# A change to a kernel

A Trainium2 kernel in raw Bass. Each change is traced through the code before it is run; then its result is given, and at the end why.

## The inputs

From the reference program:

~~~python
kernel_name = 'mk_macaron_d2_jaxref_r8_fcd4b0'
~~~

The reference program's inputs, by name, type and shape:

~~~text
L0_attn_x: float32 [16, 256, 128]
L0_attn_Wq: float32 [256, 128]
L0_attn_bq: float32 [256]
L0_attn_Wk: float32 [256, 128]
L0_attn_bk: float32 [256]
L0_attn_Wv: float32 [128, 128]
L0_attn_bv: float32 [128]
L0_attn_Wo: float32 [128, 128]
L0_attn_bo: float32 [128]
L0_attn_head_norm_w: float32 [16, 8]
L0_attn_lq1: float32 [16, 8]
L0_attn_lk1: float32 [16, 8]
L0_attn_lq2: float32 [16, 8]
L0_attn_lk2: float32 [16, 8]
L0_ffn_router_w: float32 [8, 128]
L0_ffn_experts_bias: float32 [8]
L0_ffn_w1: float32 [8, 128, 256]
L0_ffn_w3: float32 [8, 128, 256]
L0_ffn_w2: float32 [8, 256, 128]
L0_ffn_sw1: float32 [1, 128, 256]
L0_ffn_sw3: float32 [1, 128, 256]
L0_ffn_sw2: float32 [1, 256, 128]
L1_attn_q_w: float32 [128, 128]
L1_attn_k_w: float32 [128, 128]
L1_attn_v_w: float32 [128, 128]
L1_attn_o_w: float32 [128, 128]
L1_attn_cs_w1: float32 [32, 128]
L1_attn_cs_b1: float32 [32]
L1_attn_cs_w2: float32 [16, 32]
L1_attn_cs_b2: float32 [16]
L1_attn_decay_params: float32 [16, 8]
L1_ffn_ln_gamma: float32 [128]
L1_ffn_ln_beta: float32 [128]
L1_ffn_fc1_q: int32 [128, 512]
L1_ffn_fc1_scales: float32 [1, 512]
L1_ffn_fc1_bias: float32 [512]
L1_ffn_fc2_q: int32 [512, 128]
L1_ffn_fc2_scales: float32 [4, 128]
L1_ffn_fc2_bias: float32 [128]
~~~

## The kernel

This version passes the check below. Parts that the changes do not touch are left out, as marked.

~~~python
from contextlib import ExitStack
import numpy as np
import concourse.bass as bass
from concourse import mybir
F32 = mybir.dt.float32
F32R = mybir.dt.float32r
F16 = mybir.dt.float16
BF16 = mybir.dt.bfloat16
I32 = mybir.dt.int32
ALU = mybir.AluOpType
ACT = mybir.ActivationFunctionType
AX = mybir.AxisListType
P = 128
TG = 4
GN = TG * P
# ... lines 16 to 18 left out
SLOT = 256
# ... lines 20 to 28 left out
        self.engine, self.sem, self.n = engine, sem, 0
# ... lines 30 to 42 left out
    def sem(self, name):
        sem = self.nc.alloc_semaphore(f"{self.prefix}_{name}")
        self.sems.append(sem)
        return sem
# ... lines 47 to 50 left out
def wait_apart(engine, sem, value, made):
    if not isinstance(value, int):
        value = engine.compute_val(value)
        engine.wait_ge(made, 1)
    engine.wait_ge(sem, value)
class Steps:
    def __init__(self, engine, sem, per_round):
        self.engine, self.sem, self.per_round = engine, sem, per_round
    def begin(self, g):
        self.g, self.k = g, 0
    def __call__(self, instruction, apart=None):
# ... lines 62 to 70 left out
class ExpertWeights:
    def __init__(self, nc, ctx, w, tiles):
        self.w = w
        D, E = w["router_T"].shape
        NE, H = E + 1, w["w1"].shape[2]
        NC = H // P
        nm = Names(nc, ctx, "exp")
# ... lines 78 to 85 left out
        self.earlier = nm.sb("earlier", [P, P], F16)
# ... lines 87 to 100 left out
        self.before = nm.sb("before", [P, P], F32)
# ... lines 102 to 118 left out
def sorted_moe(nc, tag, x, ident, neghalf, made, ew, first_layer, fetched_here, x_in=None, later=None, deq=None, ahead=0, fetch=None, begin=None):
# ... lines 120 to 164 left out
    with ExitStack() as ctx:
        nm = Names(nc, ctx, tag)
# ... lines 167 to 247 left out
        xT_ready = nm.sem("xT_ready")
# ... lines 249 to 379 left out
        def _(a):
# ... lines 381 to 383 left out
            def normalise(g):
                a.wait_ge(shift_ready, g - ahead + 1)
                if g - ahead >= 2:
                    a.wait_ge(xn_lo, g - 1)
                for t in range(TG):
                    n = g * TG + t
                    last = nc.scalar.activation(xn[:, g % 2, t], x[:, n], ACT.Identity, bias=shift[:, n:n + 1], scale=rstd[:, n:n + 1])
                last.then_inc(xn_ready, 1)
# ... lines 392 to 407 left out
            def shared_high(g):
                for c in range(NC):
# ... lines 410 to 413 left out
                    nc.scalar.activation(h_hi[:, n % HR], h[:, c], ACT.Copy).then_inc(s_hi, 1)
# ... lines 415 to 419 left out
            def item_high(i):
# ... lines 421 to 423 left out
                nc.scalar.activation(h_hi[:, i % HR], h[:, i % 2], ACT.Copy).then_inc(hi_ready, 1)
            def keep_y(s):
# ... lines 426 to 429 left out
                nc.scalar.activation(y_sb[:, s % YR].rearrange("p j d -> p (j d)"), o_ps[:, i % 2, 0:J * P], ACT.Copy).then_inc(y_ready, 1)
            order = [E] + list(range(E)) if first_layer else []
            if begin:
                a.wait_ge(made, 1)
# ... lines 434 to 471 left out
        def _(dve):
# ... lines 473 to 560 left out
            def split_down(part):
                dve.wait_ge(down_in, 32)
                step(nc.vector.tensor_copy(ew.down_hi[:, part], down[:, part]))
                nc.vector.tensor_tensor(ew.down_lo[:, part], down[:, part], ew.down_hi[:, part], ALU.subtract).then_inc(down_split, 1)
# ... lines 565 to 594 left out
            def dequantize():
                q1, q2, s1, s2, cols = later.q1, later.q2, later.s1, later.s2, later.cols
# ... lines 597 to 599 left out
                nc.vector.tensor_scalar(w1g[:], w1[:], cols[:, 0:1], None, ALU.mult).then_inc(deq_own, 1)
# ... lines 601 to 606 left out
                nc.vector.tensor_tensor(deq.bias1[:], b_ps[:, 0:deq.NC], cols[:, 2:2 + deq.NC], ALU.add).then_inc(bias1_ready, 1)
# ... lines 608 to 757 left out
        def _(pe):
            def transpose_x(g):
                pe.wait_ge(xn_lo, g - ahead + 1)
                if g - ahead >= 2:
                    pe.wait_ge(xT_ready, g - 1)
# ... lines 763 to 767 left out
            def router_product(g):
                pe.wait_ge(xT_ready, g - ahead + 1)
                if g > ahead:
                    pe.wait_ge(rows_ready, sum(end <= g for _, end in BATCHES))
                for t in range(TG):
                    cols = slice(t * P, (t + 1) * P)
# ... lines 774 to 790 left out
            def shared_up(g):
                for c in range(NC):
                    n = g * NC + c
                    for which, ps, done in ((0, g_ps, s_g), (1, u_ps, s_u)):
                        if n >= 2:
                            pe.wait_ge(s_act if which == 0 else s_h, n - 1)
                        cols = slice(c * P, (c + 1) * P)
# ... lines 798 to 800 left out
            def shared_down(g):
# ... lines 802 to 804 left out
                for t in range(TG):
                    n = 0
                    cols = slice(t * P, (t + 1) * P)
# ... lines 808 to 859 left out
            def half_down(k):
# ... lines 861 to 863 left out
                for j in range(J):
                    n = 0
                    for c in range(NC):
                        cols = slice(c * SLOT + j * P, c * SLOT + (j + 1) * P)
# ... lines 868 to 872 left out
            def expert_down(s):
# ... lines 874 to 877 left out
                for j in range(J):
                    n = 0
                    for c in range(NC):
                        cols = slice(c * SLOT + j * P, c * SLOT + (j + 1) * P)
# ... lines 882 to 955 left out
        nm = Names(nc, ctx, "fetched")
# ... lines 957 to 960 left out
class DiffWeights:
    def __init__(self, nc, ctx, w):
        self.w = w
        nm = Names(nc, ctx, "later")
        D, QKV = w["wqkv"].shape
        HD = w["rope_cos"].shape[2]
# ... lines 967 to 988 left out
class LastWeights:
# ... lines 990 to 992 left out
        NF, (D, CS) = w["wv_f"].shape[0], w["cs_w1T"].shape
        nm = Names(nc, ctx, "last")
# ... lines 995 to 998 left out
        self.cols = nm.sb("cols", [P, 2 + F // P], F32)
# ... lines 1000 to 1008 left out
    def load(self, sp):
# ... lines 1010 to 1014 left out
        sp.dma_start(self.cols[:], w["ffn1_cols"]).then_inc(self.ffn_in, 16)
# ... lines 1016 to 1027 left out
        nm = Names(nc, ctx, "deq")
# ... lines 1029 to 1039 left out
        nm = Names(nc, ctx, "next")
# ... lines 1041 to 1051 left out
def quantized_ffn(nc, tag, x, ident, neghalf, made, w, out_tiles=None, stored=None, ew=None, fetch=None, following=None):
    NC = w.NC
    NG = x.shape[1] // TG - 1
    with ExitStack() as ctx:
        nm = Names(nc, ctx, tag)
# ... lines 1057 to 1139 left out
        def _(a):
            def high(g):
# ... lines 1142 to 1144 left out
                nc.scalar.activation(hT_hi[:, g % 2], t_ps[:], ACT.Copy).then_inc(hT_hi_ready, 1)
# ... lines 1146 to 1150 left out
            def keep_x(g):
                a.wait_ge(keep_ready, g + 1)
                a.wait_ge(hn_ready, g + 1)
                for t in range(TG):
                    xt = x[:, g * TG + t]
# ... lines 1156 to 1167 left out
        def _(dve):
# ... lines 1169 to 1201 left out
            def normalise(g):
                dve.wait_ge(r01_ready, g + 1)
                if g >= 1:
                    dve.wait_ge(hT_in_psum, g)
                for t in range(TG):
                    last = nc.vector.tensor_scalar(hn[:, t], x[:, g * TG + t], mv[:, g % 2, t, 0:1], r01[:, g % 2, t:t + 1],
                                                   ALU.subtract, ALU.mult)
                last.then_inc(hn_ready, 1)
# ... lines 1210 to 1277 left out
        def _(pe):
# ... lines 1279 to 1294 left out
            def down(g):
# ... lines 1296 to 1301 left out
                for t in range(TG):
                    cols = slice(t * P, (t + 1) * P)
# ... lines 1304 to 1316 left out
def diff_attention(nc, tag, x, ident, neghalf, made, later, ew, routed):
    HEADS, HD = 16, 8
    MAPS = 2 * HEADS
    CH = MAPS // 4
    S = 2 * P
# ... lines 1322 to 1327 left out
    QKV = 3 * MAPS * HD - MAPS * HD // 2
    QK = MAPS * HD
    PARTS = ((0, QK), (QK, QKV))
    LO = 32
    SCALE = HD ** -0.5
    PACK = 32
    USED = 3 * HD + 1
    LATE = P - USED + 1
# ... lines 1336 to 1341 stand in the diff
        nm = Names(nc, ctx, tag)
        qkv_bias, wo_bias, head_w, lam_in = later.qkv_bias, later.wo_bias, later.head_w, later.lam_in
        rope_cos, rope_sin = later.rope_cos, later.rope_sin
        wqkv_hi = nm.sb("wqkv_hi", [P, QKV], F16)
        wqkv_lo = nm.sb("wqkv_lo", [P, QKV], F16)
# ... lines 1347 to 1358 left out
        xT_hi = nm.sb("xT_hi", [P, S], F16)
        xT_lo = nm.sb("xT_lo", [P, S], F16)
        two_ones = nm.sb("two_ones", [P, P], F16)
        wo_rows = nm.sb("wo_rows", [P, P], F16)
        v_new = nm.sb("v_new", [P, 2, HEADS, HD], F32)
        v = nm.sb("v", [P, 2, 2, HEADS, PACK], F32)
        by_cos = nm.sb("by_cos", [P, 2, 2 * MAPS, HD], F32)
        by_sin = nm.sb("by_sin", [P, 2 * MAPS, HD], F32)
        rot = by_cos
# ... lines 1368 to 1388 left out
        on = osq
        onT = nm.sb("onT", [P, S], F32)
# ... lines 1391 to 1393 left out
        m_ps = nm.ps("m_ps", [P, 2, 512], F32)
# ... lines 1395 to 1397 left out
        if routed:
# ... lines 1399 to 1416 left out
            r_ps = m_ps[:, 1, 0:TG * E].rearrange("p (t e) -> p t e", e=E)
            c_ps = m_ps[:, 1, 0:(TG + 1) * E].rearrange("p (t e) -> p t e", e=E)
# ... lines 1419 to 1422 left out
        prepared = nm.sem("prepared")
# ... lines 1424 to 1431 left out
        rstd_ready = nm.sem("rstd_ready")
        xn_ready = nm.sem("xn_ready")
# ... lines 1434 to 1440 stand in the diff
        pack_hi = nm.sem("pack_hi")
        pack_lo = nm.sem("pack_lo")
# ... lines 1443 to 1449 left out
        peakT_ready = nm.sem("peakT_ready")
# ... lines 1451 to 1460 left out
        o_weighted = nm.sem("o_weighted")
# ... lines 1462 to 1468 left out
        onT_ready = nm.sem("onT_ready")
# ... lines 1470 to 1473 left out
        n_xn_ready = nm.sem("n_xn_ready")
# ... lines 1475 to 1502 left out
        def below(b, n):
            return isinstance(b, int) and b < n
# ... lines 1505 to 1510 left out
        def _(sp):
# ... lines 1512 to 1516 left out
            def spread_triangles(b):
                wait_apart(sp, packT_ready, b * 4 + 4, made)
# ... lines 1519 to 1525 left out
            def peaks(b, i):
                first, n, cols = ((0, CH, slice(P, S)), (0, CH // 2, slice(0, P)), (CH // 2, CH // 2, slice(0, P)))[i]
                sp.wait_ge(peakT_ready, b * 3 + i + 1)
                if i == 1:
                    sp.wait_ge(tri_ready, (b + 1) * 128)
                for c in range(n):
                    sp.dma_start(qT[USED - 1::PACK, b % 3, first + c, cols], peakT[i][4 * c:4 * c + 4]).then_inc(peaks_in[i], 16)
# ... lines 1533 to 1541 left out
            def keys(A, B, C, D, par):
# ... lines 1543 to 1546 left out
                for half in range(2):
# ... lines 1548 to 1550 left out
                    wait_apart(sp, packT_ready, A * 4 + (4 if half else 1), made)
                    if C is not None:
                        wait_apart(sp, st_ready, C * STEPS + HALF * (half + 1), made)
# ... lines 1554 to 1570 left out
        def _(pool):
# ... lines 1572 to 1594 left out
            def keep_v(b, par):
                new = v_new[:].rearrange("p j h d -> p (j h) d")
                to = v[:, par].rearrange("p j h w -> p (j h) w")
                nc.gpsimd.tensor_copy(to[:, :, HD + 1:2 * HD + 1], new)
                nc.gpsimd.tensor_tensor(v[:, par, :, :, 0:HD], v_new[:],
                                        branch[:].unsqueeze(1).unsqueeze(3).broadcast_to([P, 2, HEADS, HD]), ALU.mult).then_inc(v_ready, 1)
            scale_of(0)
            pool.wait_ge(packs_ready, 4)
            nc.gpsimd.memset(v[:, :, :, :, HD:HD + 1].rearrange("p a b c d -> p (a b c) d"), 1.0).then_inc(packs_ready, 1)
            nc.gpsimd.memset(k_pack[:, :, :, 3 * HD:3 * HD + 1].rearrange("p a b c -> p (a b) c"), 1.0).then_inc(packs_ready, 1)
# ... lines 1605 to 1609 left out
                nc.gpsimd.indirect_dma_start(
                    out=ew.xs, out_offset=bass.IndirectOffsetOnAxis(ap=ew.rows[:, k, g * TG + t:g * TG + t + 1], axis=0),
                    in_=ew.xh[:, g % 2, t], in_offset=None).then_inc(scattered[g % 2], 16)
            def turn(A, B, C, D, par):
                norms, routes, places, sends = groups(D)
                for u in range(STEPS):
                    if C is not None:
                        key, m0, n = unit(u)
                        wait_apart(pool, exp_ready, C * STEPS + u + 1, made)
# ... lines 1619 to 1625 stand in the diff
                        scatter(sends[0], sends[1] + SEND_AT[sends[2] - sends[1]].index(u))
                    if A is not None:
                        if u in (17, 18):
                            j = u - 17
                            wait_apart(pool, pack_hi, A * 4 + 3 + j, made)
                            nc.gpsimd.tensor_tensor(q_pack[:, j, :, HD:2 * HD], rot[:, j, 0:MAPS],
# ... lines 1632 to 1639 stand in the diff
                            nc.gpsimd.tensor_tensor(rot[:, j], by_cos[:, j], by_sin[:], ALU.add).then_inc(rot_ready, 1)
                    if B is not None and u == 4:
                        if D is not None:
# ... lines 1643 to 1651 stand in the diff
                            weigh_fetched(A)
                        if u in ADD_AT:
# ... lines 1654 to 1656 left out
        def _(a):
# ... lines 1658 to 1660 left out
            nc.scalar.activation(v[:].rearrange("p a b c d -> p (a b c d)"), zeros(4 * HEADS * PACK), ACT.Copy, scale=0.0).then_inc(packs_ready, 1)
            def normalise(g, tiles):
                if tiles[0] == 0:
                    a.wait_ge(n_shift_ready, g + 1)
                    if g >= 1:
                        a.wait_ge(n_lo, g)
                for t in tiles:
                    last = nc.scalar.activation(n_xn[:, t], x[:, g * TG + t], ACT.Identity, bias=n_shift[:, t:t + 1], scale=n_rstd[:, t:t + 1])
                last.then_inc(n_xn_ready, 1)
# ... lines 1670 to 1674 left out
            def keep_peaks(b, i):
                n = MAPS if i == 0 else MAPS // 2
                a.wait_ge(peakT_in_psum, b * 3 + i + 1)
                if not below(b, 1):
                    a.wait_ge(peaks_in[i], b * 4 * n)
                nc.scalar.activation(peakT[i], m16[1][0:n, 0:P], ACT.Copy).then_inc(peakT_ready, 1)
            def turn(A, B, C, D, par):
                norms, routes, places, sends = groups(D)
                for u in range(STEPS):
                    if B is not None and u == 17:
                        keep_peaks(B, 0)
                    if D is not None and u == 3:
                        a.wait_ge(pv_done, (D + 1) * PAIRS)
                        a.wait_ge(o_in_psum, D * 2 + 1)
                        nc.scalar.activation(oT[:, 0], ot_ps[:, 0], ACT.Copy).then_inc(oT_copied, 1)
                    if C is not None:
                        a.wait_ge(st_ready, C * STEPS + u + 1)
                        if not (below(C, 1) and u < RING):
# ... lines 1693 to 1696 left out
                        if u == 14:
                            a.wait_ge(pv_done, C * PAIRS + PAIRS // 2)
                            if not below(C, 1):
# ... lines 1700 to 1709 stand in the diff
                    g = routes if u == 3 and places is None else norms if u == 21 and norms == routed - 1 else None
                    if g is not None:
                        a.wait_ge(n_xT_in_psum, g + 1)
                        nc.scalar.activation(ew.xT[:, g].rearrange("p a n -> p (a n)"), m16[1], ACT.Copy).then_inc(n_xT_ready, 1)
                    if D is not None:
                        if u == 8:
                            guess_rms(D)
                        if u == 13:
                            a.wait_ge(onT_in_psum, D + 1)
                            nc.scalar.activation(onT[:], m_ps[:, 0, 0:S], ACT.Copy).then_inc(onT_ready, 1)
                    if A is not None:
                        if u == 2:
                            a.wait_ge(xT_in_psum, A + 1)
                            nc.scalar.activation(xT_hi[:], m_ps[:, 0, 0:S], ACT.Copy, bias=1.0).then_inc(xT_hi_ready, 1)
                        if u == 4 and below(A, 2):
                            nc.scalar.activation(k_one[:, par].rearrange("p r c s -> p (r c s)").bitcast(F32), zeros(2 * CH * S),
                                                 ACT.Copy, scale=0.0).then_inc(packs_ready, 1)
# ... lines 1727 to 1745 stand in the diff
                                    a.wait_ge(packs_ready, 6)
                                else:
                                    a.wait_ge(packT_in_psum, A * 4)
                            src = rot[:, j, MAPS:].unsqueeze(2).broadcast_to([P, MAPS, 2, HD])
                            dst = k_pack[:, j, :, 0:2 * HD].rearrange("p m (r d) -> p m r d", d=HD)
                            nc.scalar.activation(dst, src, ACT.Copy).then_inc(pack_hi, 1)
                        if u == 15:
                            a.wait_ge(packT_in_psum, A * 4 + 1)
                            if not below(A, 1):
# ... lines 1755 to 1757 left out
                            nc.scalar.activation(kT[:, 0:4], m16[0].rearrange("p (c q) -> p c q", q=S),
                                                 ACT.Copy).then_inc(packT_ready, 1)
                        if u in (20, 21):
                            j = u - 20
                            a.wait_ge(packT_in_psum, A * 4 + 2 + j)
                            nc.scalar.activation(qT[:, A % 3, :, j * P:(j + 1) * P], m16[1 - j].rearrange("p (c q) -> p c q", q=P),
                                                 ACT.Copy).then_inc(packT_ready, 1)
                    if B is not None and u == 22:
                        keep_peaks(B, 1)
                    if A is not None and u == 23:
                        a.wait_ge(packT_in_psum, A * 4 + 4)
                        nc.scalar.activation(kT[:, 4:8], m16[0].rearrange("p (c q) -> p c q", q=S),
                                             ACT.Copy).then_inc(packT_ready, 1)
            turns(a, turn)
        @block.vector
        def _(dve):
# ... lines 1774 to 1791 left out
            def fold_bias():
# ... lines 1793 to 1800 left out
                nc.vector.tensor_tensor(wqkv_lo[:], folded, wqkv_hi[:], ALU.subtract).then_inc(prepared, 1)
# ... lines 1802 to 1804 left out
            def prepare_packs():
# ... lines 1806 to 1809 left out
                nc.vector.tensor_copy(ident_h[:], ident[:]).then_inc(prepared, 1)
            def prepare_branch():
# ... lines 1812 to 1823 left out
                nc.vector.tensor_scalar(branch[:], branch[:], -LAMBDA_INIT, None, ALU.add).then_inc(prepared, 1)
# ... lines 1825 to 1830 left out
            def weigh(b, half):
# ... lines 1832 to 1834 left out
                d_step(nc.vector.reciprocal(inv[:], m_ps[:].rearrange("p j (m w) -> p j m w", w=PACK)[:, :, :, HD]))
                cols = m_ps[:].rearrange("p j (h w) -> p (j h) w", w=2 * PACK)[:, :, HD + 1:2 * PACK - HD - 1]
                om = cols.rearrange("p a (r c) -> p a r c", r=2)[:, :, :, 0:HD]
                nc.vector.tensor_tensor(weighted[:].rearrange("p j h r d -> p (j h) r d"), om,
                                        inv[:].rearrange("p j (h r) -> p (j h) r", r=2).unsqueeze(3).broadcast_to([P, HEADS, 2, HD]),
                                        ALU.mult).then_inc(o_weighted, 1)
            def combine(b, half):
                dve.wait_ge(o_weighted, b * 2 + half + 1)
                heads = slice(8 * half, 8 * half + 8)
# ... lines 1844 to 1848 left out
                nc.vector.tensor_scalar(ms[:, :, heads], ms[:, :, heads], 1.0 / HD, RMS_EPS, ALU.mult, ALU.add).then_inc(ms_ready, 1)
            def rotate(A, j):
                hf = HD // 2
                if not below(A, 1):
# ... lines 1853 to 1865 stand in the diff
                last.then_inc(rope_taken, 1)
            own = Counted(dve, n_own)
            flat = "p t e -> p (t e)"
            def norm_part(g, u):
# ... lines 1870 to 1874 left out
                if u == 2:
                    own.settle()
                    for t in range(TG):
                        last = nc.vector.bn_aggr(n_mv[:, t], n_stats[:, t])
# ... lines 1879 to 1885 stand in the diff
                    dve.wait_ge(n_hi, g + 1)
                    nc.vector.tensor_copy(n_words[:, g % 2, :, 1], ew.pair_row[:, g * TG:(g + 1) * TG])
# ... lines 1888 to 1977 left out
            def turn(A, B, C, D, par):
                norms, routes, places, sends = groups(D)
                for u in range(STEPS):
# ... lines 1981 to 1986 left out
                    if norms is not None:
                        norm_part(norms, u)
# ... lines 1989 to 1994 left out
                    if u == 14 and C is not None:
                        dve.wait_ge(pv_done, C * PAIRS + PAIRS // 2)
                        if not below(C, 1):
# ... lines 1998 to 2004 stand in the diff
                                                    ALU.mult).then_inc(on_ready, 1)
                    if ew and A is not None:
                        if u == 20 and 1 <= A < NB - 1:
                            dve.wait_ge(fetch_added, A * 2)
                    if A is not None:
                        if u == 20:
                            statistics(A + 1)
                        if u == 0:
# ... lines 2013 to 2017 left out
                            if below(A, 1):
                                fold_bias()
                        if u == 3:
                            dve.wait_ge(xT_hi_ready, A + 1)
                            nc.vector.scalar_tensor_tensor(xT_lo[:], m_ps[:, 0, 0:S], 1.0, xT_hi[:],
                                                           ALU.add, ALU.subtract).then_inc(xT_ready, 1)
                            if below(A, 1):
# ... lines 2025 to 2034 stand in the diff
                    if D is not None:
                        if u == 6:
# ... lines 2037 to 2039 left out
                        if u == 16:
                            dve.wait_ge(y_in_psum, D + 1)
                            xs = x[:, bass.ds(D * 2, 2)]
                            nc.vector.tensor_tensor(xs, xs, m_ps[:, 1, 0:S].rearrange("p (j d) -> p j d", d=P),
# ... lines 2044 to 2051 left out
        def _(pe):
            def scores(B, u, par):
                if below(B, 1) and u == 0:
                    pe.wait_ge(prepared, 3)
                if not (below(B, 1) and u < 2):
# ... lines 2057 to 2099 left out
            def values(b, pair, par):
                u = 2 * pair
                pe.wait_ge(prob_ready, b * STEPS + u + 2)
                if u == 0:
                    pe.wait_ge(v_ready, b + 1)
                    if not below(b, 1):
# ... lines 2106 to 2109 left out
                for part in ((1,) if key else (1, 0)):
                    for w in (u, u + 1):
                        _, m0, n = unit(w)
                        pr = prob[:, w % RING].rearrange("p (m q) -> p m q", m=n)
                        for i in range(n):
                            c, r = divmod((m0 + i) % 16, 4)
                            col = (c % 2) * S + part * P
                            src = pr[:, i, 0:P] if key else pr[:, i, part * P:(part + 1) * P]
                            last = nc.tensor.matmul(ot_ps[32 * r:32 * r + 32, c // 2, col:col + P],
                                                    v[:, par, key, (m0 + i) // 2], src,
                                                    start=bool(key) and c % 2 == 0, stop=not key, skip_group_check=True)
                last.then_inc(pv_done, 1)
# ... lines 2122 to 2128 stand in the diff
                pe.wait_ge(n_lo, g + 1)
                for part in range(2):
                    for t in range(TG):
                        c0 = part * GN + t * P
                        last = nc.tensor.transpose(m16[1][:, c0:c0 + P], ew.xh[:, g % 2, t, part * P:(part + 1) * P], ident_h[:])
                last.then_inc(n_xT_in_psum, 1)
            def router_product(g):
                pe.wait_ge(n_xT_ready, g + 1)
                for t in range(TG):
                    cols = slice(t * P, (t + 1) * P)
                    for i, (part, w) in enumerate(((0, ew.router_hi), (0, ew.router_lo), (1, ew.router_hi))):
                        last = nc.tensor.matmul(r_ps[:, t], ew.xT[:, g, part, cols], w[:], start=(i == 0), stop=(i == 2))
# ... lines 2141 to 2147 left out
                                            start=False, stop=(d == TG), skip_group_check=True)
                last.then_inc(ranks_in_psum, 1)
# ... lines 2150 to 2155 stand in the diff
                    if A is not None and B is None and u in FILL:
                        keep_busy(FILL[u])
# ... lines 2158 to 2167 left out
                    if u == 0 and C is not None:
                        pe.wait_ge(max_ready, (C + 1) * STEPS)
                        pe.wait_ge(peakT_ready, C * 3 + 2)
                        nc.tensor.transpose(m16[1][0:MAPS // 2, 0:P], peak[:, MAPS + MAPS // 2:], ident_h[:]).then_inc(peakT_in_psum, 1)
                    if u == 1 and A is not None:
                        pe.wait_ge(xn_ready, A + 1)
                        if not below(A, 1):
                            pe.wait_ge(packT_ready, A * 4)
                        for j in range(2):
                            last = nc.tensor.transpose(m_ps[:, 0, j * P:(j + 1) * P], xn[:, j], ident[:])
                        last.then_inc(xT_in_psum, 1)
                    if u == 2 and routes is not None and places is None:
                        pe.wait_ge(peakT_ready, C * 3 + 3)
                        transpose_x(routes)
                    if u == 2 and places is not None and routes is None:
                        pe.wait_ge(peakT_ready, C * 3 + 3)
                        ranks(places)
                    if norms is not None and norms == routed - 1:
                        if u == 20:
                            pe.wait_ge(o_weighted, C * 2 + 1)
                            transpose_x(norms)
                        if u == 22:
                            router_product(norms)
                    if u == 17 and B is not None:
                        if D is not None:
# ... lines 2193 to 2199 stand in the diff
                        b, half = (D, 1) if u == 5 else (C, 0)
                        pe.wait_ge(oT_copied, (b * 2 + half + 1) * 2)
                        if u == 5:
                            if A is not None:
                                pe.wait_ge(xT_ready, A + 1)
                            if C is not None:
                                pe.wait_ge(peakT_ready, C * 3 + 3)
# ... lines 2207 to 2212 left out
                            pe.wait_ge(o_weighted, D * 2 + 1)
                        else:
                            if D is not None:
                                pe.wait_ge(onT_ready, D + 1)
# ... lines 2217 to 2223 stand in the diff
                            if j and u == 17 and B is not None:
                                pe.wait_ge(peakT_ready, B * 3 + 1)
                            for c in range(4):
# ... lines 2227 to 2254 stand in the diff
                    if routes is not None and u == 13:
                        bank_free(A, D)
                        if places is None:
                            router_product(routes)
                        else:
                            ranks(routes)
                    if u == 15 and D is not None:
                        pe.wait_ge(onT_ready, D + 1)
                        if routes is not None:
                            pe.wait_ge(logits_taken, routes + 1)
# ... lines 2265 to 2280 stand in the diff
                                pe.wait_ge(onT_ready, D + 1)
                        else:
                            pe.wait_ge(packT_ready, A * 4 + 3)
                        for c in range(4):
                            for j in range(2):
                                last = nc.tensor.transpose(m16[0][:, c * S + j * P:c * S + (j + 1) * P],
                                                           k_pack[:, j, 4 * (h4 + c):4 * (h4 + c) + 4].rearrange("p m e -> p (m e)"), ident_h[:])
                        last.then_inc(packT_in_psum, 1)
                    if A is not None and u in (19, 20):
                        j = u - 19
                        pe.wait_ge(pack_lo_q, A * 2 + j + 1)
                        if B is not None:
                            pe.wait_ge(peakT_ready, B * 3 + 1)
                        if C is not None:
                            pe.wait_ge(o_weighted, C * 2 + 1)
# ... lines 2296 to 2301 left out
                    if B is not None and u == 21:
# ... lines 2303 to 2305 left out
                        elif C is not None:
                            pe.wait_ge(o_weighted, C * 2 + 1)
# ... lines 2308 to 2310 left out
            for n, (lo, hi) in enumerate(PARTS):
                last = nc.tensor.matmul(ot_ps[:, n, 0:hi - lo], o[:, 0].rearrange("p h d -> p (h d)"), later.wqkv[:, lo:hi], start=True, stop=True)
            last.then_inc(means_in_psum, 1)
            turns(pe, turn)
def linear_attention(nc, tag, x, ident, neghalf, made, later, norm):
# ... lines 2316 to 2318 left out
    S = 2 * P
# ... lines 2320 to 2324 left out
    with ExitStack() as ctx:
        nm = Names(nc, ctx, tag)
# ... lines 2327 to 2336 left out
        xT_hi = nm.sb("xT_hi", [P, 2, GN], F16)
        xT_lo = nm.sb("xT_lo", [P, 2, GN], F16)
# ... lines 2339 to 2352 left out
        prepared = nm.sem("prepared")
# ... lines 2354 to 2360 left out
        xT_ready = nm.sem("xT_ready")
# ... lines 2362 to 2411 left out
        def _(a):
            a.wait_ge(later.lin_in, later.LIN_LOADS)
            nc.scalar.activation(tbase[:], rows[:, 1:2], ACT.Tanh, scale=0.5).then_inc(base_ready, 1)
            def normalise(g, b):
                a.wait_ge(norm.shift_ready, g + 1)
                if not early(g, 1):
                    a.wait_ge(xT_in_psum, g)
                for t in range(TG):
                    last = nc.scalar.activation(xn[:, t], x[:, g * TG + t], ACT.Identity,
                                                bias=norm.shift[:, g * TG + t:g * TG + t + 1], scale=norm.rstd[:, g * TG + t:g * TG + t + 1])
                last.then_inc(xn_ready, 1)
            def high(g, b):
                a.wait_ge(xT_in_psum, g + 1)
                nc.scalar.activation(xT_hi[:, b], tkq_ps[:], ACT.Copy).then_inc(xT_hi_ready, 1)
# ... lines 2426 to 2437 left out
            def copy_kq(g, b, which):
                a.wait_ge(kq_in_psum, g * 2 + which + 1)
                nc.scalar.activation((kT, qT)[which][:, b], tkq_ps[:], ACT.Copy).then_inc(kq_ready, 1)
            def copy_v(g, f):
# ... lines 2442 to 2444 left out
                nc.scalar.activation(v_sb[:, (f // 2) % 2], v_ps[:, 1], ACT.Copy).then_inc(v_copied, 1)
            normalise(0, 0)
            a.wait_ge(prepared, 1)
# ... lines 2448 to 2471 left out
        def _(dve):
# ... lines 2473 to 2494 left out
            def low(g, b):
                dve.wait_ge(xT_hi_ready, g + 1)
                nc.vector.tensor_tensor(xT_lo[:, b], tkq_ps[:], xT_hi[:, b], ALU.subtract).then_inc(xT_ready, 1)
# ... lines 2498 to 2513 left out
            nc.vector.tensor_scalar(half_b2[:], rows[:, 0:1], 0.5, None, ALU.mult).then_inc(prepared, 1)
# ... lines 2515 to 2561 left out
        def _(pe):
# ... lines 2563 to 2573 left out
            def hidden(g, b):
                pe.wait_ge(xT_ready, g + 1)
# ... lines 2576 to 2578 left out
            def project(g, b, which):
                if which == 1:
                    pe.wait_ge(kq_ready, g * 2 + 1)
                three(tkq_ps[:], w_hi[:, which], w_lo[:, which], b).then_inc(kq_in_psum, 1)
# ... lines 2583 to 2598 left out
            pe.wait_ge(prepared, 1)
# ... lines 2600 to 2622 left out
class Begin:
    def __init__(self, x, x_tiles, x_in, ident, ident_in, neghalf, made, experts):
        self.x, self.x_tiles, self.x_in = x, x_tiles, x_in
        self.ident, self.ident_in, self.neghalf, self.made = ident, ident_in, neghalf, made
        self.experts = experts
    def load(self, sp):
        n = self.x_tiles.shape[1] // len(self.x_in)
        for q, arrived in enumerate(self.x_in):
            tiles = slice(q * n, (q + 1) * n)
            sp.dma_start(self.x[:, tiles], self.x_tiles[:, tiles]).then_inc(arrived, 16)
            if q == 0:
                sp.dma_start(self.ident[:], self.ident_in).then_inc(self.experts.consts_in, 16)
                self.experts.load_consts(sp)
    def clear(self, dve):
        T = self.x_tiles.shape[1]
        dve.memset(self.neghalf[:], -0.5)
        dve.memset(self.x[:, T:], 0.0).then_inc(self.made, 1)
def build(nc, phases, x_d, const, ins, out_d):
    T = x_d.shape[0] * x_d.shape[1] // P
    NG = T // TG
    with ExitStack() as ctx:
        nm = Names(nc, ctx, "all")
        x = nm.sb("x", [P, T + TG, P], F32)
        ident = nm.sb("ident", [P, P], F32)
        neghalf = nm.sb("neghalf", [P, 64], F32)
        stored = nm.sem("stored")
        made = nm.sem("made")
# ... lines 2650 to 2654 left out
        begin = Begin(x, x_tiles, x_in, ident, const["ident"], neghalf, made, experts)
        if "a" not in phases:
            with nc.Block() as block:
# ... lines 2658 to 2665 left out
                def _(dve):
                    begin.clear(dve)
                    dve.wait_ge(made, 1)
# ... lines 2669 to 2674 left out
        last = LastWeights(nc, ctx, ins)
# ... lines 2676 to 2765 left out
~~~

## The check

Each version is built for the chip and then run in the instruction-level simulator with its race detector on. The run must end, and the outputs must be finite and agree with the reference within bounds. A version can fail by a data race, a semaphore race, a deadlock, NaN or inf, wrong values, a read of memory that it has not written, or a refusal by the build. The simulator fills memory that was never written with NaN and refuses most reads of bytes that still belong to an earlier tile. The race detector takes semaphore waits and drains, with what follows from them, as order. Queue order serves between TensorE's matmuls and transposes, except in the row-tile case below; on another engine it does not order a compute instruction's write after an earlier compute instruction's read, whatever the distance. It also counts as data races, when nothing orders them, two engines on one PSUM bank and 32-partition quadrant, reads included; two matmuls from different row tiles of one tiling mode into one bank and quadrant; and two Pool instructions in which different Q7 cores both read or both write the same 16 partitions, the cores being counted from each operand's start partition. A wait on an engine's compute instruction covers its earlier compute instructions. Most reads of SBUF or PSUM bytes last written under another tensor's name are refused, padding included.

## Change 1, to the kernel above

~~~diff
--- before.py
+++ after.py
@@ -1336,6 +1336,7 @@
     RMS_EPS = 1e-6
     FILL = {1: 5, 3: 5, 8: 8, 12: 8, 14: 9, 17: 4}
     WEIGH_AT = 1
+    NORMALISE_AT = {8: (0,), 9: (1, 2), 11: (3,)}
     ADD_AT = (3, 6)
     SEND_AT = {4: (16, 18, 20, 22), 8: (10, 13, 16, 18, 19, 20, 22, 23)}
     with ExitStack() as ctx:
@@ -1434,7 +1435,8 @@
         xT_in_psum = nm.sem("xT_in_psum")
         xT_hi_ready = nm.sem("xT_hi_ready")
         xT_ready = nm.sem("xT_ready")
-        qkv_in_psum = nm.sem("qkv_in_psum")
+        qk_in_psum = nm.sem("qk_in_psum")
+        v_in_psum = nm.sem("v_in_psum")
         rope_taken = nm.sem("rope_taken")
         v_taken = nm.sem("v_taken")
         rot_ready = nm.sem("rot_ready")
@@ -1619,7 +1621,7 @@
                         pr = prob[:, u % RING].rearrange("p (m q) -> p m q", m=n)[:, :, 0:P]
                         nc.gpsimd.affine_select(out=pr, in_=pr, compare_op=ALU.is_ge, fill=0.0, base=0,
                                                 pattern=[[0, n], [1, P]], channel_multiplier=-1).then_inc(prob_ready, 1)
-                    if norms is not None and u == 6:
+                    if norms is not None and u == 5:
                         pool.wait_ge(n_var_ready, norms + 1)
                         nc.gpsimd.tensor_tensor(n_rstd[:], n_var[:], neghalf[:, 0:TG], ALU.pow).then_inc(n_rstd_ready, 1)
                     if sends and u in SEND_AT[sends[2] - sends[1]]:
@@ -1632,8 +1634,8 @@
                                                     q_pack[:, j, :, 0:HD], ALU.subtract).then_inc(pack_lo_q, 1)
                         if u == 21:
                             scale_of(A + 1)
-                        if u in (9, 12):
-                            j = (u - 9) // 3
+                        if u in (8, 10):
+                            j = (u - 8) // 2
                             pool.wait_ge(rope_taken, A * 2 + j + 1)
                             if not below(A, 1):
                                 pool.wait_ge(pack_lo, A * 2)
@@ -1643,9 +1645,9 @@
                             wait_apart(pool, pv_done, (D + 1) * PAIRS, made)
                         if below(B, 1):
                             pool.wait_ge(prepared, 3)
-                        wait_apart(pool, v_taken, B * 2 + 2, made)
+                        wait_apart(pool, v_taken, B + 1, made)
                         keep_v(B, 1 - par)
-                    if D is not None and u == 8:
+                    if D is not None and u == 9:
                         rms_of(D)
                     if ew and A is not None and 1 <= A < NB - 1:
                         if u == WEIGH_AT:
@@ -1700,10 +1702,10 @@
                                 a.wait_ge(o_in_psum, C * 2)
                             nc.scalar.activation(oT[:, 0], ot_ps[:, 0], ACT.Copy).then_inc(oT_copied, 1)
                     if norms is not None:
-                        if u in (10, 11):
-                            normalise(norms, (0, 1) if u == 10 else (2, 3))
-                        if u == 16:
-                            a.wait_ge(n_xn_ready, 2 * norms + 2)
+                        if u in NORMALISE_AT:
+                            normalise(norms, NORMALISE_AT[u])
+                        if u == 13:
+                            a.wait_ge(n_xn_ready, len(NORMALISE_AT) * (norms + 1))
                             if norms >= 2:
                                 a.wait_ge(scattered[norms % 2], norms // 2 * 2 * TG * 16)
                             nc.scalar.activation(ew.xh[:, norms % 2, :, 0:P], n_xn[:], ACT.Copy).then_inc(n_hi, 1)
@@ -1727,19 +1729,18 @@
                         if u == 5 and below(A, 1):
                             a.wait_ge(lam_summed, 1)
                             nc.scalar.activation(lam_exp[:], lam_sum[:], ACT.Exp).then_inc(lam_exped, 1)
-                        if u in (9, 12):
-                            j = (u - 9) // 3
-                            a.wait_ge(rope_taken, A * 2 + j + 1)
+                        if u == 12:
+                            a.wait_ge(v_in_psum, A + 1)
                             if B is not None:
                                 a.wait_ge(v_ready, B + 1)
-                            nc.scalar.activation(v_new[:, j].rearrange("p h d -> p (h d)"), m_ps[:, 1, QK:QKV - QK], ACT.Copy).then_inc(v_taken, 1)
+                            nc.scalar.activation(v_new[:].rearrange("p j h d -> p (j h d)"), m_ps[:, 0, 0:S], ACT.Copy).then_inc(v_taken, 1)
                         if u in (16, 17):
                             j = u - 16
                             src = rot[:, j, 0:MAPS].unsqueeze(2).broadcast_to([P, MAPS, 2, HD])
                             dst = q_pack[:, j].rearrange("p m (r d) -> p m r d", d=2 * HD)[:, :, :, 0:HD]
                             nc.scalar.activation(dst, src, ACT.Copy).then_inc(pack_hi, 1)
-                        if u in (12, 13):
-                            j = u - 12
+                        if u in (10, 12):
+                            j = (u - 10) // 2
                             a.wait_ge(rot_ready, A * 2 + j + 1)
                             if j == 0:
                                 if below(A, 1):
@@ -1853,13 +1854,13 @@
                     dve.wait_ge(pack_hi, A * 4)
                     dve.wait_ge(pack_lo, A * 2)
                     dve.wait_ge(pack_lo_q, A * 2)
-                dve.wait_ge(qkv_in_psum, A * 2 + j + 1)
-                qk = m_ps[:, :, 0:QK].rearrange("p b (m d) -> p b m d", d=HD)
-                if j:
-                    dve.wait_ge(rot_ready, A * 2 + 1)
+                dve.wait_ge(qk_in_psum, A + 1)
+                qk = m_ps[:, :, j * QK:(j + 1) * QK].rearrange("p b (m d) -> p b m d", d=HD)
                 cos = by_cos[:, j].rearrange("p (b m) d -> p b m d", b=2)
                 sin = by_sin[:].rearrange("p (b m) d -> p b m d", b=2)
                 nc.vector.tensor_tensor(cos, qk, rope_cos[:, j].unsqueeze(1).unsqueeze(1).broadcast_to([P, 2, MAPS, HD]), ALU.mult)
+                if j:
+                    dve.wait_ge(rot_ready, A * 2 + 1)
                 for lo, hi in ((0, hf), (hf, 0)):
                     last = nc.vector.tensor_tensor(sin[:, :, :, lo:lo + hf], qk[:, :, :, hi:hi + hf],
                                                    rope_sin[:, j, lo:lo + hf].unsqueeze(1).unsqueeze(1).broadcast_to([P, 2, MAPS, hf]), ALU.mult)
@@ -1879,7 +1880,7 @@
                     own.mark(last)
                     own.settle()
                     nc.vector.tensor_scalar(n_var[:], n_mv[:, :, 1], LN_EPS, None, ALU.add).then_inc(n_var_ready, 1)
-                if u == 9:
+                if u == 7:
                     dve.wait_ge(n_rstd_ready, g + 1)
                     nc.vector.scalar_tensor_tensor(n_shift[:], n_mv[:, :, 0], -1.0, n_rstd[:], ALU.mult, ALU.mult).then_inc(n_shift_ready, 1)
                 if u == 17:
@@ -1998,7 +1999,7 @@
                             dve.wait_ge(o_in_psum, C * 2)
                         nc.vector.tensor_copy(oT[:, 1], ot_ps[:, 1]).then_inc(oT_copied, 1)
                     if D is not None:
-                        if u == 10:
+                        if u == 11:
                             dve.wait_ge(rms_ready, D + 1)
                             nc.vector.tensor_tensor(on[:].rearrange("p j h d -> p (j h) d"), o[:].rearrange("p j h d -> p (j h) d"),
                                                     rms[:].rearrange("p j h -> p (j h)").unsqueeze(2).broadcast_to([P, 2 * HEADS, HD]),
@@ -2025,10 +2026,10 @@
                                 prepare_packs()
                         if u == 16 and below(A, 1):
                             prepare_branch()
-                        if u in (8, 11):
-                            rotate(A, (u - 8) // 3)
-                        if u in (13, 14):
-                            j = u - 13
+                        if u in (7, 9):
+                            rotate(A, (u - 7) // 2)
+                        if u in (12, 13):
+                            j = u - 12
                             dve.wait_ge(pack_hi, A * 4 + 1 + j)
                             nc.vector.tensor_tensor(k_pack[:, j, :, 2 * HD:3 * HD], rot[:, j, MAPS:],
                                                     k_pack[:, j, :, 0:HD], ALU.subtract).then_inc(pack_lo, 1)
@@ -2122,7 +2123,7 @@
             def bank_free(A, D):
                 if A is not None:
                     pe.wait_ge(rope_taken, A * 2 + 2)
-                    pe.wait_ge(v_taken, A * 2 + 2)
+                    pe.wait_ge(v_taken, A + 1)
                 else:
                     pe.wait_ge(o_weighted, D * 2 + 2)
             def transpose_x(g):
@@ -2150,6 +2151,10 @@
             def keep_busy(n):
                 for i in range(n if ew else 0):
                     nc.tensor.matmul(st_ps[:, i % 2], ew.ident_h[:], ew.up_hi[:, 0].rearrange("p a h -> p (a h)"), start=True, stop=True)
+            def project(out, j, cols):
+                for i, (xt, wt) in enumerate(((xT_hi, wqkv_hi), (xT_hi, wqkv_lo), (xT_lo, wqkv_hi))):
+                    last = nc.tensor.matmul(out, xt[:, j * P:(j + 1) * P], wt[:, cols], start=(i == 0), stop=(i == 2))
+                return last
             def turn(A, B, C, D, par):
                 norms, routes, places, sends = groups(D)
                 for u in range(STEPS):
@@ -2193,7 +2198,7 @@
                             pe.wait_ge(x_added, D + 1)
                         elif A is not None:
                             pe.wait_ge(rope_taken, A * 2 + 2)
-                            pe.wait_ge(v_taken, A * 2 + 2)
+                            pe.wait_ge(v_taken, A + 1)
                         pe.wait_ge(max_ready, B * STEPS + 16)
                         nc.tensor.transpose(m16[1][0:MAPS, 0:P], peak[:, 0:MAPS], ident_h[:]).then_inc(peakT_in_psum, 1)
                     if (u == 5 and D is not None) or (u == 17 and C is not None):
@@ -2217,7 +2222,7 @@
                                 pe.wait_ge(x_added, D + 1)
                             elif A is not None:
                                 pe.wait_ge(rope_taken, A * 2 + 2)
-                                pe.wait_ge(v_taken, A * 2 + 2)
+                                pe.wait_ge(v_taken, A + 1)
                             if A is not None:
                                 pe.wait_ge(packT_ready, A * 4 + 1)
                         for j in range(2):
@@ -2227,28 +2232,27 @@
                                 last = nc.tensor.transpose(m_ps[:, j, c * P:(c + 1) * P],
                                                            oT[:, c // 2, (c % 2) * S + j * P:(c % 2) * S + (j + 1) * P], ident[:])
                         last.then_inc(o_in_psum, 1)
-                    if u in (7, 10) and A is not None:
-                        j = (u - 7) // 3
+                    if u == 7 and A is not None:
                         pe.wait_ge(xT_ready, A + 1)
                         if below(A, 1):
                             pe.wait_ge(prepared, 1)
-                        if j == 1:
-                            pe.wait_ge(rope_taken, A * 2 + 1)
-                            pe.wait_ge(v_taken, A * 2 + 1)
-                        else:
-                            if C is not None:
-                                pe.wait_ge(peakT_ready, C * 3 + 3)
-                            if D is not None:
-                                pe.wait_ge(o_weighted, D * 2 + 2)
-                        for part, (lo, hi) in enumerate(PARTS):
-                            out = m_ps[:, part, 0:hi - lo]
-                            for i, (xt, wt) in enumerate(((xT_hi, wqkv_hi), (xT_hi, wqkv_lo), (xT_lo, wqkv_hi))):
-                                last = nc.tensor.matmul(out, xt[:, j * P:(j + 1) * P], wt[:, lo:hi], start=(i == 0), stop=(i == 2))
-                        last.then_inc(qkv_in_psum, 1)
+                        if C is not None:
+                            pe.wait_ge(peakT_ready, C * 3 + 3)
+                        if D is not None:
+                            pe.wait_ge(o_weighted, D * 2 + 2)
+                        for j in range(2):
+                            for part in range(2):
+                                last = project(m_ps[:, part, j * QK:(j + 1) * QK], j, slice(part * QK, (part + 1) * QK))
+                        last.then_inc(qk_in_psum, 1)
+                    if u == 11 and A is not None:
+                        pe.wait_ge(rope_taken, A * 2 + 2)
+                        for j in range(2):
+                            last = project(m_ps[:, 0, j * P:(j + 1) * P], j, slice(2 * QK, QKV))
+                        last.then_inc(v_in_psum, 1)
                     if u == 13 and D is not None:
                         pe.wait_ge(on_ready, D + 1)
                         if A is not None:
-                            pe.wait_ge(rope_taken, A * 2 + 2)
+                            pe.wait_ge(v_taken, A + 1)
                         for j in range(2):
                             last = nc.tensor.transpose(m_ps[:, 0, j * P:(j + 1) * P], on[:, j].rearrange("p h d -> p (h d)"), ident[:])
                         last.then_inc(onT_in_psum, 1)
@@ -2265,16 +2269,17 @@
                             if places is not None:
                                 pe.wait_ge(ranks_taken, routes + 1)
                         if A is not None:
-                            pe.wait_ge(v_taken, A * 2 + 2)
+                            pe.wait_ge(rope_taken, A * 2 + 2)
                         for j in range(2):
                             out = m_ps[:, 1, j * P:(j + 1) * P]
                             nc.tensor.matmul(out, two_ones[:], wo_rows[:], start=True, stop=False)
                             last = nc.tensor.matmul(out, onT[:, j * P:(j + 1) * P], wo[:], start=False, stop=True)
                         last.then_inc(y_in_psum, 1)
-                    if A is not None and u in (15, 22):
-                        h4 = 0 if u == 15 else 4
-                        if u == 15:
+                    if A is not None and u in (14, 22):
+                        h4 = 0 if u == 14 else 4
+                        if u == 14:
                             pe.wait_ge(pack_lo, A * 2 + 2)
+                            pe.wait_ge(v_taken, A + 1)
                             if below(A, 1):
                                 pe.wait_ge(prepared, 2)
                             if D is not None:
~~~

### Trace

1. The hunks, in order.
- `NORMALISE_AT` is added: three pieces, tiles (0), (1,2), (3).
- `qkv_in_psum` becomes `qk_in_psum` and `v_in_psum`.
- Pool: `n_rstd` moves from step 6 to 5, the rotary add from 9/12 to 8/10, and `rms_of` from 8 to 9. `keep_v` waits on `v_taken` at `B + 1`.
- ACT: normalise runs at 8/9/11 and the `xh` high copy at 13. One V copy at 12 reads bank 0 of `m_ps`. The K pack highs run at 10/12.
- DVE: `rotate` runs at 7/9 with its `rot_ready` wait moved below the cosine product. `n_shift` runs at 7, `on` at 11, K lows at 12/13.
- PE: `project` is added. QK for both tiles is at 7, V for both at 11. `v_taken` targets become `A + 1`. The waits at 13 and 15 are exchanged, and the first K transpose moves from 15 to 14 with an added `v_taken` wait.

2. Shapes. QKV = 3*32*8 - 128 = 640 and QK = 256. At step 7 tile j, part p takes columns p*256..p*256+255 into `m_ps[:, p, j*256:(j+1)*256]`. Two tiles fill 512 fp32, exactly one 2 KiB bank, and each output stays within one bank. V takes columns 512..639, 128 wide, into bank 0 at j*128. ACT reads `m_ps[:, 0, 0:S]`, 256 values, into `v_new` viewed as (2 16 8) = 256. `rotate` reads both banks at j*256 as (b, 32, 8), the old Q and K order. Shapes and values agree.

3. Does the second tile's `start` damage the first? In bank 0, tile 0's three matmuls finish before tile 1's first one. The Trainium skill page on PSUM says a first matmul clears the bits of the whole bank and quadrants, not the data. Nothing accumulates later onto tile 0's columns, so its sums stand. The V pair at step 11 behaves likewise.

4. Bank 0 through one middle turn, up to step 17.
- Step 1: xT transposes; ACT reads at 2 and DVE at 3; `xT_ready` A+1 is awaited at 7.
- Step 5: o transposes, read by DVE; step 7 waits for `o_weighted` D*2+2.
- Step 7: QK; `rope_taken` A*2+2 is awaited at 11. That increment sits on the last sine product of `rotate(A, 1)`, which covers the cosine products.
- Step 11: V; ACT copies at 12.
- Step 13: onT waits for `v_taken` A+1.
- Step 14: K transposes into `m16[0]` wait for `pack_lo`, `v_taken` A+1, and `onT_ready` when D exists.
- Step 17: o transposes wait for `packT_ready` A*4+1.
With D absent, the `v_taken` line at 14 is what separates the ACT read from the transposes. No overlap is left.

5. Bank 1 no longer holds V. After step 7 only DVE reads it until `rope_taken` A*2+2. The router product at 13 goes through `bank_free`, which waits for that count. The output product at 15 now waits for `rope_taken` instead of `v_taken`, which is the right reader. At 17 the peak transpose waits for `x_added` or `rope_taken`. Closed.

6. Counts of `v_taken`: one per turn. ACT in turn A brings it to A+1. Pool at step 4 of the next turn, where B is the former A, waits for B+1. The `v_new` rewrite at ACT step 12 waits for `v_ready` B+1, so the pool reads are finished. For A = 0, B is None and no reader exists. `qk_in_psum` and `v_in_psum` also rise once per turn and are awaited at A+1.

7. Can the early cosine product of tile 1 race? It writes `by_cos[:, 1]`, while Pool for tile 0 reads and writes `by_cos[:, 0]` and reads `by_sin`. Old readers of `rot[:, 1]` are covered by `pack_hi` A*4, `pack_lo` A*2 and `pack_lo_q` A*2, awaited in both calls after the first block. The `by_sin` overwrite still follows `wait_ge(rot_ready, A * 2 + 1)`. For tile 0 the prior `by_sin` read is covered, because `pack_hi` A*4 follows `rot_ready` A*2. The order holds.

8. The xT operands are now read until step 11. The next `xT_hi` write on ACT waits for the next `xT_in_psum`, a later PE instruction. Matmuls complete in program order by the skill's TensorE page. The `xT_lo` write follows `xT_hi_ready`. Closed.

9. Normalise. Each group gives three increments of `n_xn_ready`. Group 0 reaches 3 by step 11, group 1 reaches 6, and the wait is 3*(norms+1) at 13. Only tiles (0) performs the `n_shift_ready` and `n_lo` waits, and it comes first. `n_shift` at DVE 7 follows `n_rstd` at Pool 5, which follows `n_var`. Overwriting them for the next group comes after DVE waited for `n_hi` at 17, and `n_hi` followed all the reads.

10. Could the `xh` wait at 13 demand scatters issued later in the same turn? For norms = 2 it needs 128, all 8 scatters of group 0. The last send of any turn is at Pool step 22 or 23, and Pool there has waited for `exp_ready` past step 16. With C present, the old wait at ACT step 16 would have hung on such a send, so those sends belong to earlier turns. `groups` is left out, but moving from 16 to 13 crosses no completing send.

11. Cyclic waits with the new steps.
- DVE 7 needs PE 7, which needs `o_weighted` D*2+2. The DVE line that calls `weigh(D, 1)` is left out; a D block at u == 6 is printed, and PE was already at 7.
- Pool 8 needs DVE 7 and ACT's exponential 8.
- DVE 9 needs Pool 8; PE 11 needs DVE 9; ACT 10 needs Pool 8.
- Pool 10 needs DVE 9; ACT 12 needs PE 11 and Pool 10.
- Pool 9 supplies DVE 11. PE 13 needs DVE 11 and ACT 12; ACT 13 needs PE 13.
- DVE 13 needs ACT 12; PE 14 needs DVE 13 and ACT 13.
Every edge goes to an equal or earlier step, and within ACT step 12 the exponential precedes the V copy. No cycle shows.

12. K pack writes. ACT at 10 waits for `packT_in_psum` A*4, or `packs_ready` 6 in the first block, whose printed ACT increment is at step 4. `pack_hi` order is k0, k1, q0, q1, matching the waits A*4+1+j and A*4+3+j. The PE order 14, 19, 20, 22 preserves the `packT_in_psum` counts. `prepared` 2 for step 14 comes at DVE step 3.

13. Weighing these, the riskiest new access is the first K transpose into bank 0 at step 14, close behind ACT's V copy. `pe.wait_ge(v_taken, A + 1)` in that block closes it. What remains is only the unprinted lines in `groups` and the weighing steps. The forecast is that the version passes.

Verdict before the run: it passes the check (chance of passing: 88 in 100).

### Result

The version passed the check. It also gave the right result on a Trainium2 chip.

## Why change 1 passed

A near version failed with a data race:

~~~text
PsumBankConflict: PSUM bank conflict (core 0): DVE READ(diff_m_ps) and the earlier PE WRITE(diff_m_ps) both use PSUM bank 6, partitions 0-31, and nothing orders them: the earlier instruction is PE instruction #1608 and engine DVE is only synchronized with PE instructions through #1597.
Prior Instruction I-13260 :  PE Matmult out=[dt.float32@diff_m_ps_set+256:[[1024, 128], [1, 256]]] in=[dt.float16@diff_wqkv_hi_set:[[640, 128], [1, 256]], dt.float16@diff_xT_lo_set+128:[[256, 128], [1, 128]]] start_tensor_calc=False stop_tensor_calc=True tile_size=(128, 128) tile_position=(0, 0) 
[cut]
~~~

From that version to this one (the hunks that bear on the fault; 9 others are left out):

~~~diff
--- before.py
+++ after.py
@@ -1855,11 +1855,11 @@
                     dve.wait_ge(pack_lo, A * 2)
                     dve.wait_ge(pack_lo_q, A * 2)
-                dve.wait_ge(qk_in_psum, A * 2 + j + 1)
+                dve.wait_ge(qk_in_psum, A + 1)
                 qk = m_ps[:, :, j * QK:(j + 1) * QK].rearrange("p b (m d) -> p b m d", d=HD)
-                if j:
-                    dve.wait_ge(rot_ready, A * 2 + 1)
                 cos = by_cos[:, j].rearrange("p (b m) d -> p b m d", b=2)
                 sin = by_sin[:].rearrange("p (b m) d -> p b m d", b=2)
                 nc.vector.tensor_tensor(cos, qk, rope_cos[:, j].unsqueeze(1).unsqueeze(1).broadcast_to([P, 2, MAPS, HD]), ALU.mult)
+                if j:
+                    dve.wait_ge(rot_ready, A * 2 + 1)
                 for lo, hi in ((0, hf), (hf, 0)):
                     last = nc.vector.tensor_tensor(sin[:, :, :, lo:lo + hf], qk[:, :, :, hi:hi + hf],
@@ -2233,19 +2233,18 @@
                                                            oT[:, c // 2, (c % 2) * S + j * P:(c % 2) * S + (j + 1) * P], ident[:])
                         last.then_inc(o_in_psum, 1)
-                    if u in (7, 8) and A is not None:
-                        j = u - 7
-                        if j == 0:
-                            pe.wait_ge(xT_ready, A + 1)
-                            if below(A, 1):
-                                pe.wait_ge(prepared, 1)
-                            if C is not None:
-                                pe.wait_ge(peakT_ready, C * 3 + 3)
-                            if D is not None:
-                                pe.wait_ge(o_weighted, D * 2 + 2)
-                        for part in range(2):
-                            last = project(m_ps[:, part, j * QK:(j + 1) * QK], j, slice(part * QK, (part + 1) * QK))
+                    if u == 7 and A is not None:
+                        pe.wait_ge(xT_ready, A + 1)
+                        if below(A, 1):
+                            pe.wait_ge(prepared, 1)
+                        if C is not None:
+                            pe.wait_ge(peakT_ready, C * 3 + 3)
+                        if D is not None:
+                            pe.wait_ge(o_weighted, D * 2 + 2)
+                        for j in range(2):
+                            for part in range(2):
+                                last = project(m_ps[:, part, j * QK:(j + 1) * QK], j, slice(part * QK, (part + 1) * QK))
                         last.then_inc(qk_in_psum, 1)
-                    if u == 10 and A is not None:
-                        pe.wait_ge(rope_taken, A * 2 + 1)
+                    if u == 11 and A is not None:
+                        pe.wait_ge(rope_taken, A * 2 + 2)
                         for j in range(2):
                             last = project(m_ps[:, 0, j * P:(j + 1) * P], j, slice(2 * QK, QKV))
~~~

The easiest place to break is QK at PE step 7. Both token tiles share banks: tile 0 fills columns 0..255 and tile 1 columns 256..511 of each half of `m_ps`. In this version `last.then_inc(qk_in_psum, 1)` follows the loop over both tiles, and `rotate` waits with `dve.wait_ge(qk_in_psum, A + 1)`. No DVE read of QK starts before all twelve matmuls are done.

The near version incremented after each tile, at steps 7 and 8, and DVE waited for `A * 2 + j + 1`. Tile 0's rotation could then read the banks while PE wrote tile 1. The message names that write: `diff_m_ps_set+256`, from `diff_xT_lo_set+128` and `diff_wqkv_hi_set` at offset 0, is tile 1's third matmul for part 0. DVE was synchronized only through #1597, before #1608. The exact DVE instruction is not printed; likely a product of `rotate(A, 0)`.

Disjoint columns do not help. The deciding rule, one engine at a time on a bank and 32-partition quadrant, is in the message and in the Trainium skill's PSUM page. The kernel before the change was protected by `pe.wait_ge(rope_taken, A * 2 + 1)` ahead of tile 1. At step 11, `pe.wait_ge(rope_taken, A * 2 + 2)` keeps the V matmuls off the last rotary reads.

The trace in hindsight. The forecast was right. Steps 4 to 6 carried it: QK, V and later users of each bank are separated by `rope_taken` and `v_taken`, and `qk_in_psum` is counted once per turn. None asked whether tile 0's DVE read could meet tile 1's PE write, the near version's fault; step 3 tested only the clearing of bits.
Step 12 is false in "whose printed ACT increment is at step 4": two ACT increments of `packs_ready` are printed for the first block, the other on the zeroing of `v` before the turns.
Step 4 is false in saying that, with D absent, the `v_taken` line at 14 is what separates the ACT read from the transposes. `pe.wait_ge(pack_lo, A * 2 + 2)` in the same block already does so: DVE's second K low waits for `pack_hi` A*4+2, which ACT raises at step 12 after its V copy. The added wait is redundant there. Step 10 rested on `groups`, step 11 on the unprinted call of `weigh(D, 1)`, and steps 4 and 13 on the unprinted placement of `m16[0]`. The pass settles the deadlock doubts of steps 10 and 11.

To carry over. When two tiles' matmul outputs are packed into one PSUM bank and 32-partition quadrant, check that the count releasing the first reader is reached only after the last matmul into that bank and quadrant, or that the later matmuls wait for the reader.
